# A change to a kernel

A Trainium2 kernel in raw Bass. Each change is traced through the code before it is run; then its result is given, and at the end why.

## The inputs

From the reference program:

~~~python
kernel_name = 'mk_dlrm_tower_d1_rec_r8_1f33e9'
~~~

The reference program's inputs, by name, type and shape:

~~~text
dense_ctx: float32 [512, 16]
ids: int32 [512, 32]
tbl_0: float32 [1250, 16]
tbl_1: float32 [1250, 16]
tbl_2: float32 [1250, 16]
tbl_3: float32 [125000, 16]
tbl_4: float32 [1000, 16]
tbl_5: float32 [125000, 16]
tbl_6: float32 [1000, 16]
tbl_7: float32 [1000, 16]
tbl_8: float32 [1250, 16]
tbl_9: float32 [1000, 16]
tbl_10: float32 [1000, 16]
tbl_11: float32 [125000, 16]
tbl_12: float32 [12500, 16]
tbl_13: float32 [125000, 16]
tbl_14: float32 [1000, 16]
tbl_15: float32 [1000, 16]
tbl_16: float32 [12500, 16]
tbl_17: float32 [1250, 16]
tbl_18: float32 [1250, 16]
tbl_19: float32 [1250, 16]
tbl_20: float32 [1000, 16]
tbl_21: float32 [12500, 16]
tbl_22: float32 [12500, 16]
tbl_23: float32 [1250, 16]
tbl_24: float32 [125000, 16]
tbl_25: float32 [12500, 16]
tbl_26: float32 [125000, 16]
tbl_27: float32 [1250, 16]
tbl_28: float32 [1250, 16]
tbl_29: float32 [12500, 16]
tbl_30: float32 [1250, 16]
tbl_31: float32 [1250, 16]
W_top1: float32 [208, 512]
b_top1: float32 [512]
W_top2: float32 [512, 256]
b_top2: float32 [256]
W_top3: float32 [256, 1]
L0_rec_W0: float32 [32, 32, 64]
L0_rec_W1: float32 [32, 64, 64]
L0_rec_W2: float32 [32, 64, 64]
~~~

## The kernel

This version passes the check below. Parts that the changes do not touch are left out, as marked.

~~~python
from contextlib import ExitStack
import concourse.bass as bass
from concourse import mybir
F32 = mybir.dt.float32
I32 = mybir.dt.int32
ALU = mybir.AluOpType
ACT = mybir.ActivationFunctionType
AX_X = mybir.AxisListType.X
P = 128
BATCH, FIELDS, DIM, HID = 512, 32, 16, 64
CHUNK = 32
N = CHUNK * DIM
PAIR = 2 * N
PAIRS = BATCH // (2 * CHUNK)
STREAMS = 2
MREP = 4
HROWS = P // MREP
TILES = FIELDS // MREP
HHALF = HID // HROWS
L0TILES = FIELDS // 2 // MREP
QUART = 4
GATHERS = 2 * CHUNK // QUART
F_TOP1, F_TOP2 = 512, 256
BLOCKS = [(0, 0, N, 0, GATHERS // 2), (0, N, N, GATHERS // 2, GATHERS // 2)]
BLOCKS += [(pair, 0, PAIR, 0, GATHERS) for pair in range(1, PAIRS)]
LAST = len(BLOCKS) - 1
def stream(b):
    return BLOCKS[b][0] % STREAMS
def turn(b):
    return sum(1 for a in range(b) if stream(a) == stream(b))
BEGUN = [(0, 0), (1, 0), (0, 1), (1, 1), (2, 0), (0, 2), (1, 2), (2, 1),
         (0, 3), (2, 2), (0, 4), (1, 3), (1, 4), (2, 3),
         (0, 5), (2, 4), (0, 6), (1, 5), (1, 6), (2, 5),
         (0, 7), (2, 6), (0, 8), (1, 7), (1, 8), (2, 7), (2, 8)]
INSIDE = {(0, 1): 4, (0, 2): 2}
SPREAD = [(1, 0), (1, 1), (2, 0), (1, 2), (2, 1), (2, 2)]
POOL_TILES = {(1, 0): 0, (1, 1): 2, (2, 0): 1, (2, 1): 3, (1, 2): 3, (2, 2): 3, (1, 3): 3, (1, 4): 3,
              (2, 3): 3, (2, 4): 3, (1, 5): 3, (1, 6): 4, (2, 5): 4, (2, 6): 5, (1, 7): 4, (1, 8): 5,
              (2, 7): 5, (2, 8): 3}
FIRST_GATHERS = 2 * GATHERS
GATHERS_IN = {(1, 1): (8, 2), (2, 0): (5,), (1, 2): (8, 0, 4), (2, 1): (2, 2, 1), (0, 3): (2,),
# ... lines 42 to 44 left out
SPLIT = {8: (3, 3, 2), 7: (3, 2, 2), 6: (3, 3), 5: (3, 2), 4: (2, 2), 3: (3,), 2: (2,)}
SPLIT_LAST = (2, 2, 1)
VTILES = 9
PRING = 4
FRING = 3
RRING = 3
GRING = 4
IN_FLIGHT = 3
FIELDS_ORDER = [0, 1, 6, 2, 3, 7, 4, 5]
def vector_units(step):
    layer, b = step
    if layer == 0:
        if b < 2:
            return [(0, 0, 1), (0, 1, 1), (0, 2, 2), (0, L0TILES, 1)]
        return [(0, 0, L0TILES)]
    units = [(0, t, 2) for t in range(0, TILES, 2)] if step in ((1, 0), (1, 1)) else [(0, 0, 3), (0, 3, 3), (0, 6, 2)]
    t = 0
    for nt in SPLIT[TILES - POOL_TILES[step]] if step != BEGUN[-1] else SPLIT_LAST:
        units.append((1, t, nt))
        t += nt
    assert t == TILES - POOL_TILES[step]
    return units
def pool_units(step):
    layer, b = step
    if layer == 0:
        return [(0, L0TILES)] if b > 1 else []
    return [(1, t) for t in range(TILES - POOL_TILES[step], TILES)]
def tensor_units(step):
    v, p = len(vector_units(step)), len(pool_units(step))
    if step[0] == 0:
        return [("v", u) for u in range(v)] + [("p", u) for u in range(p)]
    order, done, tiles = [], 0, 0
    for u in range(v):
        order.append(("v", u))
        tiles += vector_units(step)[u][2]
        while done < p and tiles >= 3 + 2.5 * done and u < v - 1:
            order.append(("p", done))
            done += 1
        if u == v - 2:
            order += [("p", m) for m in range(done, p)]
    return order
def vector_program():
    program = []
    for step in BEGUN:
        mine = [(step, u) for u in range(len(vector_units(step)))]
        if step in INSIDE:
            at = next(i for i, (outer, u) in enumerate(program)
                      if outer == BEGUN[BEGUN.index(step) - 1] and u == INSIDE[step])
            program[at:at] = mine
        else:
            program += mine
    return program
def tensor_program():
    program = []
    for step in BEGUN:
        mine = [(step, who, u) for who, u in tensor_units(step)]
        if step in INSIDE:
            at = program.index((BEGUN[BEGUN.index(step) - 1], "v", INSIDE[step]))
            program[at:at] = mine
        else:
            program += mine
    for step in SPREAD:
        for g in range(HHALF):
            made = VECTOR[spread_after(step, g) - 1]
            at = program.index((made[0], "v", made[1])) + 1
            while program[at][1] == "spread":
                at += 1
            program.insert(at, (step, "spread", g))
    return program
VECTOR = vector_program()
def vectors_to(step):
    return max(i for i, (of, _) in enumerate(VECTOR) if of == step) + 1
def source(step):
    return step[0] - 1, step[1]
FACTORS = list(dict.fromkeys((step, vector_units(step)[u][0]) for step, u in VECTOR))
FACTOR_USED = [max(i for i, (step, u) in enumerate(VECTOR) if (step, vector_units(step)[u][0]) == entry) + 1
               for entry in FACTORS]
def factor_free(entry):
    e = FACTORS.index(entry)
    return FACTOR_USED[e - FRING] if e >= FRING else 0
def spread_after(step, g):
    return max(factor_free((step, g)), min(vectors_to(source(step)) + 1, VECTOR.index((step, 0))))
TENSOR = tensor_program()
ORDER = sorted(BEGUN, key=lambda step: max(i for i, (of, who, u) in enumerate(TENSOR) if of == step))
POOLS = [(step, u) for step in BEGUN for u in range(len(pool_units(step)))]
POOLS_USED = [(step, u) for step, who, u in TENSOR if who == "p"]
assert VECTOR == [(step, u) for step, who, u in TENSOR if who == "v"]
assert sorted(POOLS) == sorted(POOLS_USED)
def pools_to(step):
    return max([i + 1 for i, (of, _) in enumerate(POOLS) if of == step], default=0)
def pools_used_to(step):
    return max([i + 1 for i, (of, _) in enumerate(POOLS_USED) if of == step], default=0)
SPREADS = [(step, g) for step, who, g in TENSOR if who == "spread"]
COPIED = [step for step in BEGUN if step in SPREAD and pool_units(step)]
def places():
    at, out = 0, []
    for step, u in VECTOR:
        nt = vector_units(step)[u][2]
        if at + nt > VTILES:
            at = 0
        over = [j for j, (first, tiles, _) in enumerate(out) if first < at + nt and at < first + tiles]
        out.append((at, nt, over[-1] + 1 if over else 0))
        at += nt
    return out
PLACES = places()
PLANE = [entry for entry in POOLS if entry[0][0]]
PRODUCT_USED = [POOLS_USED.index(entry) + 1 for entry in PLANE]
COLUMNS = [0]
for _step, _u in VECTOR:
    COLUMNS.append(COLUMNS[-1] + vector_units(_step)[_u][2] * BLOCKS[_step[1]][2])
def sum_places():
    places, due = {}, list(ORDER)
    for i in range(len(VECTOR)):
        while due and vectors_to(due[0]) <= i + 1 and COLUMNS[i + 1] - COLUMNS[vectors_to(due[0])] >= 6 * PAIR:
            places.setdefault(i, []).append(due.pop(0))
    return places, due
SUMS_AFTER, SUMS_LAST = sum_places()
RELU_LAG, SPREAD_LAG, RELAY_LAG, OWN_LEAD = PAIR, PAIR, 9 * PAIR, 2 * PAIR
def scalar_program():
    due = []
    for step in BEGUN:
        due.append((COLUMNS[vectors_to(step)] + RELU_LAG, "relu", step, 0))
        for g in range(HHALF if step[0] else 1):
            free = COLUMNS[factor_free((step, g))]
            if step in SPREAD:
                if step in COPIED and g == 1:
                    due.append((COLUMNS[spread_after(step, g)] + SPREAD_LAG, "copy", step, g))
            elif step[0]:
# ... lines 173 to 177 left out
SCALAR = scalar_program()
PUT = [(step, g) for what, step, g in SCALAR if what == "put"]
assert [step for what, step, g in SCALAR if what == "relu"] == ORDER
assert [step for what, step, g in SCALAR if what == "copy"] == COPIED
def cin_dlrm(nc, table, ids, first_row, unit, w0a, w0b, w0c, w1, w2, wt1, bt1, wt2, bt2, wt3, dense, out):
    with ExitStack() as ctx:
        def sb(name, shape, dt=F32):
            return ctx.enter_context(nc.sbuf_tensor(name, shape, dt))
        def ps(name, shape):
            return ctx.enter_context(nc.psum_tensor(name, shape, F32))
        def sem(name):
            return ctx.enter_context(nc.semaphore(name))
        fields_dram = [nc.dram_tensor(f"fields{b}", (2 * FIELDS, block[2]), F32).ap()
# ... lines 191 to 193 left out
        index = sb("index", [P, PAIRS * GATHERS], I32)
        gathered = sb("gathered", [P, GRING, GATHERS, DIM])
        own = [sb(f"own{s}", [P, PAIR]) for s in range(STREAMS)]
        rotated = [sb(f"rotated{s}", [P, L0TILES, PAIR]) for s in range(STREAMS)]
        opposite = [sb(f"opposite{s}", [P, 2, PAIR // QUART]) for s in range(STREAMS)]
        fields = [sb(f"fields_sb{s}", [P, TILES, PAIR]) for s in range(STREAMS)]
        hidden = [sb(f"hidden{s}", [P, HHALF, PAIR]) for s in range(STREAMS)]
        relu_out = [sb(f"relu_out{n}", [P, N]) for n in range(RRING)]
        vz = sb("vz", [P, VTILES, PAIR])
        pz = sb("pz", [P, PRING, PAIR])
        oz = sb("oz", [P, PAIR // QUART])
        unit_sb = sb("unit_sb", [P, P])
        w0a_sb = sb("w0a_sb", [P, L0TILES * HID])
        w0b_sb = sb("w0b_sb", [P, L0TILES * HID])
        w0c_sb = sb("w0c_sb", [P, MREP, HID])
        w_sb = [sb("w0_sb", [P, L0TILES, HID]),
                sb("w1_sb", [P, HHALF * TILES, HID]), sb("w2_sb", [P, HHALF * TILES, HID])]
        feats = [sb(f"feats{layer}", [P, PAIRS, CHUNK]) for layer in range(3)]
# ... lines 212 to 226 left out
        rows_in = [sem(f"rows_in{b}") for b in range(len(BLOCKS))]
        scratch_in = [[sem(f"scratch_in{s}_{c}") for c in range(2)] for s in range(STREAMS)]
        own_in = [sem(f"own_in{s}") for s in range(STREAMS)]
        rotated_in = [[sem(f"rotated_in{s}_{t}") for t in range(L0TILES)] for s in range(STREAMS)]
        opposite_in = [sem(f"opposite_in{s}") for s in range(STREAMS)]
        fields_in = [[sem(f"fields_in{s}_{t}") for t in range(TILES)] for s in range(STREAMS)]
        w0_in, w0_ready, w1_in, w2_in = sem("w0_in"), sem("w0_ready"), sem("w1_in"), sem("w2_in")
        unit_in = sem("unit_in")
        top_in, stack01_in, stack2_in = sem("top_in"), sem("stack01_in"), sem("stack2_in")
        factor_put, factor_spread, hidden_copied = sem("factor_put"), sem("factor_spread"), sem("hidden_copied")
        vz_ready, vz_used = sem("vz_ready"), sem("vz_used")
        pz_ready, pz_used = sem("pz_ready"), sem("pz_used")
# ... lines 239 to 243 left out
        def factor_of(step, g):
            half = BLOCKS[step[1]][2] // 2
            return factor[FACTORS.index((step, g)) % FRING][:, :, 0:half]
        def acc_of(step, ab):
            return acc[ab * HID:(ab + 1) * HID, ORDER.index(step) % 2, 0:BLOCKS[step[1]][2] // 2]
        def relu_of(step):
            return relu_out[ORDER.index(step) % RRING][:, 0:BLOCKS[step[1]][2] // 2]
        def hidden_of(step, g):
            _, col, cols, _, _ = BLOCKS[step[1]]
            return hidden[stream(step[1])][:, g, col:col + cols]
        def landed(b):
            return 16 * (turn(b) + 1)
        def relay_count(step):
            return 32 * sum(1 for of in BEGUN[:BEGUN.index(step) + 1] if of not in SPREAD and of[0]
                            and stream(of[1]) == stream(step[1]))
        def top1_bank(m):
            return factor[m // 2][:, m % 2, :]
        def top2_bank(m):
            return factor[2][:, m, :]
        block = ctx.enter_context(nc.Block())
        @block.sync
        def _(sp):
            sp.dma_start(ids_sb[:, :], ids).then_inc(ids_in, 16)
            sp.dma_start(first_sb[:, :], first_row).then_inc(ids_in, 16)
            sp.dma_start(w0a_sb[:, :], w0a).then_inc(w0_in, 16)
            sp.dma_start(w0b_sb[:, :], w0b).then_inc(w0_in, 16)
            sp.dma_start(w0c_sb[:, :, :], w0c).then_inc(w0_in, 16)
            sp.dma_start(unit_sb[:, :], unit).then_inc(unit_in, 16)
            sp.dma_start(w_sb[1][:, :, :], w1).then_inc(w1_in, 16)
            sp.dma_start(w_sb[2][:, :, :], w2).then_inc(w2_in, 16)
            sp.dma_start(wt3_sb[:, :], wt3).then_inc(top_in, 16)
            sp.dma_start(bt1_sb[:, :], bt1).then_inc(top_in, 16)
            sp.dma_start(bt2_sb[:, :], bt2).then_inc(top_in, 16)
            def scratch(b):
                pair, _, _, first, rows = BLOCKS[b]
                sp.wait_ge(rows_in[b], 16 * rows)
                for c in range(2):
                    copy = fields_dram[b][c * FIELDS:(c + 1) * FIELDS, :]
                    sp.dma_start(copy.rearrange("m (q x) -> (m q) x", q=QUART),
                                 gathered[:, pair % GRING, first:first + rows, :].rearrange("p b d -> p (b d)")) \
                      .then_inc(scratch_in[stream(b)][c], 16)
            def layer0_operands(b):
                _, col, cols, _, _ = BLOCKS[b]
                span, s = fields_dram[b], stream(b)
                sp.wait_ge(scratch_in[s][0], landed(b))
                if b > 2:
                    before = (0, max(a for a in range(b) if stream(a) == s))
                    sp.wait_ge(vz_ready, vectors_to(before))
                    sp.wait_ge(factor_put, PUT.index((before, 0)) + 1)
                    sp.wait_ge(pz_ready, pools_to(before))
                sp.dma_start(own[s][:, col:col + cols],
                             span[0:FIELDS, None, :].broadcast_to([FIELDS, MREP, cols])).then_inc(own_in[s], 16)
                sp.wait_ge(scratch_in[s][1], landed(b))
                quarter = cols // QUART
                both = bass.AP(span.tensor, span.offset, [[quarter, P], [FIELDS // 2 * cols, 2], [1, quarter]])
                sp.dma_start(opposite[s][:, :, col // QUART:col // QUART + quarter], both) \
                  .then_inc(opposite_in[s], 16)
                sent = [own_in[s], opposite_in[s]]
                for t in range(L0TILES):
                    turned = bass.AP(span.tensor, span.offset + MREP * t * cols,
                                     [[cols, FIELDS], [cols, MREP], [1, cols]])
                    if len(sent) >= IN_FLIGHT:
                        sp.wait_ge(sent[-IN_FLIGHT], landed(b))
                    sp.dma_start(rotated[s][:, t, col:col + cols], turned).then_inc(rotated_in[s][t], 16)
                    sent.append(rotated_in[s][t])
            def field_tiles(b, first=0, end=TILES):
                _, col, cols, _, _ = BLOCKS[b]
                span, s = fields_dram[b], stream(b)
                if b > 2 and first == 0:
                    before = (2, max(a for a in range(b) if stream(a) == s))
                    sp.wait_ge(vz_ready, vectors_to(before))
                    sp.wait_ge(pz_ready, pools_to(before))
                for k in range(first, end):
                    t = FIELDS_ORDER[k]
                    each = bass.AP(span.tensor, span.offset + MREP * t * cols,
                                   [[0, HROWS], [cols, MREP], [1, cols]])
                    if k >= IN_FLIGHT:
                        sp.wait_ge(fields_in[s][FIELDS_ORDER[k - IN_FLIGHT]], landed(b))
                    sp.dma_start(fields[s][:, t, col:col + cols], each).then_inc(fields_in[s][t], 16)
            for b in range(2):
                scratch(b)
                layer0_operands(b)
                field_tiles(b)
            scratch(2)
            layer0_operands(2)
# ... lines 329 to 354 left out
        def _(pool):
            def gather(i):
                pair, j = divmod(i, GATHERS)
                b = next(b for b, (of, _, _, first, rows) in enumerate(BLOCKS)
                         if of == pair and first <= j < first + rows)
                if j == 0 and pair >= GRING:
                    before = max(a for a in range(len(BLOCKS)) if BLOCKS[a][0] == pair - GRING)
                    for c in range(2):
                        pool.wait_ge(scratch_in[stream(before)][c], landed(before))
                nc.gpsimd.indirect_dma_start(
                    gathered[:, pair % GRING, j, :], None, table,
                    bass.IndirectOffsetOnAxis(ap=index[:, i:i + 1], axis=0)).then_inc(rows_in[b], 16)
            def opposite_product(step):
                _, col, cols, _, _ = BLOCKS[step[1]]
                s, quarter = stream(step[1]), cols // QUART
                at = slice(col // QUART, col // QUART + quarter)
                pool.wait_ge(opposite_in[s], landed(step[1]))
                if step[1] > 2:
                    pool.wait_ge(pz_used, pools_used_to((0, step[1] - 1)))
                nc.gpsimd.tensor_tensor(oz[:, 0:quarter], opposite[s][:, 0, at], opposite[s][:, 1, at],
                                        ALU.mult).then_inc(pz_ready, 1)
            def product(step, u):
                _, col, cols, _, _ = BLOCKS[step[1]]
                s = stream(step[1])
                g, t = pool_units(step)[u]
                if step[0] == 1:
                    pool.wait_ge(fields_in[s][t], landed(step[1]))
                if u == 0 and step in SPREAD:
                    pool.wait_ge(hidden_copied, COPIED.index(step) + 1)
                elif u == 0:
                    pool.wait_ge(relayed[s][g], relay_count(step))
                at = PLANE.index((step, u))
                if at >= PRING:
                    pool.wait_ge(pz_used, PRODUCT_USED[at - PRING])
                nc.gpsimd.tensor_tensor(pz[:, at % PRING, 0:cols], fields[s][:, t, col:col + cols],
                                        hidden_of(step, g), ALU.mult).then_inc(pz_ready, 1)
            pool.wait_ge(ids_in, 32)
            nc.gpsimd.tensor_tensor(index[:, :], ids_sb[:, :], first_sb[:, :].broadcast_to([P, PAIRS * GATHERS]),
                                    ALU.add).then_inc(index_ready, 1)
            pool.wait_ge(index_ready, 1)
            for i in range(FIRST_GATHERS):
                gather(i)
            sent = FIRST_GATHERS
            for step, u in POOLS:
                if step in GATHERS_IN:
                    for i in range(sent, sent + GATHERS_IN[step][u]):
                        gather(i)
                    sent += GATHERS_IN[step][u]
                if step[0] == 0:
                    opposite_product(step)
                else:
                    product(step, u)
            assert sent == PAIRS * GATHERS, sent
        @block.vector
        def _(dve):
            dve.wait_ge(w0_in, 48)
            nc.vector.tensor_tensor(w_sb[0][:, :, :].rearrange("p t k -> p (t k)"), w0a_sb[:, :], w0b_sb[:, :],
                                    ALU.add).then_inc(w0_ready, 1)
            def product(i):
                step, u = VECTOR[i]
                layer, b = step
                _, col, cols, _, _ = BLOCKS[b]
                s = stream(b)
                g, t, nt = vector_units(step)[u]
                at, _, free = PLACES[i]
                if free:
                    dve.wait_ge(vz_used, free)
                if layer == 0 and t == L0TILES:
                    quarter = cols // QUART
                    part = slice(col // QUART, col // QUART + quarter)
                    dve.wait_ge(opposite_in[s], landed(b))
                    nc.vector.tensor_tensor(vz[:, at, 0:quarter], opposite[s][:, 0, part], opposite[s][:, 1, part],
                                            ALU.mult).then_inc(vz_ready, 1)
                    return
                if step in SPREAD:
                    dve.wait_ge(factor_spread, SPREADS.index((step, g)) + 1)
                    if g == 1 and step in COPIED:
                        dve.wait_ge(hidden_copied, COPIED.index(step) + 1)
                else:
                    dve.wait_ge(factor_put, PUT.index((step, g)) + 1)
                for tile in range(t, t + nt):
                    if layer == 0:
                        dve.wait_ge(rotated_in[s][tile], landed(b))
                    elif layer == 1 and g == 0:
                        dve.wait_ge(fields_in[s][tile], landed(b))
                src = fields[s] if layer else rotated[s]
                half = cols // 2
                nc.vector.tensor_tensor(vz[:, at:at + nt, 0:cols].rearrange("p t (a n) -> p t a n", n=half),
                                        src[:, t:t + nt, col:col + cols].rearrange("p t (a n) -> p t a n", n=half),
                                        factor_of(step, g)[:, None, :, :].broadcast_to([P, nt, 2, half]),
                                        ALU.mult).then_inc(vz_ready, 1)
            def dim_sums(step):
                layer, b = step
                pair, col, cols, _, _ = BLOCKS[b]
                first, count = col // DIM // 2, cols // DIM // 2
                dve.wait_ge(relu_done, ORDER.index(step) + 1)
                nc.vector.tensor_reduce(feats[layer][:, pair, first:first + count],
                                        relu_of(step).rearrange("p (b d) -> p b d", d=DIM),
                                        op=ALU.add, axis=AX_X).then_inc(sums_done, 1)
            for i in range(len(VECTOR)):
                product(i)
                for done in SUMS_AFTER.get(i, []):
                    dim_sums(done)
            for done in SUMS_LAST:
                dim_sums(done)
        @block.scalar
        def _(act):
            def put_factor(step, g):
                _, col, cols, _, _ = BLOCKS[step[1]]
                s = stream(step[1])
                if factor_free((step, g)):
                    act.wait_ge(vz_ready, factor_free((step, g)))
                if step[0] == 0:
                    act.wait_ge(own_in[s], landed(step[1]))
                    src = own[s][:, col:col + cols]
                else:
                    act.wait_ge(relayed[s][g], relay_count(step))
                    src = hidden_of(step, g)
                nc.scalar.activation(factor_of(step, g), src.rearrange("p (a n) -> p a n", a=2),
                                     ACT.Copy).then_inc(factor_put, 1)
            def copy_hidden(step, g):
                act.wait_ge(factor_spread, SPREADS.index((step, g)) + 1)
                before = source(step)
                if pool_units(before):
                    act.wait_ge(pz_ready, pools_to(before))
                nc.scalar.activation(hidden_of(step, g).rearrange("p (a n) -> p a n", a=2), factor_of(step, g),
                                     ACT.Copy).then_inc(hidden_copied, 1)
            def relu(step):
                n = ORDER.index(step)
# ... lines 484 to 496 left out
            def relay(step):
                _, col, cols, _, _ = BLOCKS[step[1]]
                s = stream(step[1])
                act.wait_ge(relu_done, ORDER.index(step) + 1)
                for g in range(HHALF):
                    for ab in range(2):
                        row, at = ab * HID + g * HROWS, col + ab * cols // 2
                        act.dma_start(hidden[s][:, g, at:at + cols // 2],
                                      relu_of(step)[row:row + HROWS, None, :]
                                      .broadcast_to([HROWS, MREP, cols // 2])).then_inc(relayed[s][g], 16)
            for what, step, g in SCALAR:
                if what == "put":
                    put_factor(step, g)
                elif what == "copy":
                    copy_hidden(step, g)
                else:
                    relu(step)
                    if step[0] < 2 and (step[0] + 1, step[1]) not in SPREAD:
                        relay(step)
            act.wait_ge(top_in, 112)
            for m in range(F_TOP1 // P):
                act.wait_ge(top1_ps, m + 1)
                nc.scalar.activation(top1[:, m, :], top1_bank(m),
                                     ACT.Relu, bias=bt1_sb[:, m:m + 1]).then_inc(top1_done, 1)
# ... lines 521 to 533 left out
        def _(pe):
            def spread(step, g):
                before, half = source(step), BLOCKS[step[1]][2] // 2
                pe.wait_ge(relu_done, ORDER.index(before) + 1)
                if factor_free((step, g)):
                    pe.wait_ge(vz_ready, factor_free((step, g)))
                for ab in range(2):
                    row = ab * HID + g * HROWS
                    last = nc.tensor.matmul(factor_of(step, g)[:, ab, :], unit_sb[row:row + HROWS, :],
                                            relu_of(before)[row:row + HROWS, :], start=True, stop=True)
                last.then_inc(factor_spread, 1)
            def contract(step, who, u, start, stop):
                layer, b = step
                cols = BLOCKS[b][2]
                half, quarter = cols // 2, cols // QUART
                if start and ORDER.index(step) >= 2:
                    pe.wait_ge(relu_done, ORDER.index(step) - 1)
                if who == "v":
                    g, t, nt = vector_units(step)[u]
                    i = VECTOR.index((step, u))
                    pe.wait_ge(vz_ready, i + 1)
                    at = PLACES[i][0]
                    pieces = [(g * TILES + t + j, vz[:, at + j, 0:cols]) for j in range(nt)]
                    quarters = vz[:, at, 0:quarter]
                else:
                    g, t = pool_units(step)[u]
                    pe.wait_ge(pz_ready, POOLS.index((step, u)) + 1)
                    pieces = [(g * TILES + t, pz[:, PLANE.index((step, u)) % PRING, 0:cols])] if layer else []
                    quarters = oz[:, 0:quarter]
                if layer == 0 and t == L0TILES:
                    pieces = []
                    for q in (0, 2, 1, 3):
                        part = slice(q % 2 * quarter, (q % 2 + 1) * quarter)
                        last = nc.tensor.matmul(acc_of(step, q // 2)[:, part], w0c_sb[:, q, :], quarters,
                                                start=False, stop=q % 2 == 1)
                for j, (kt, z) in enumerate(pieces):
                    for ab in range(2):
                        last = nc.tensor.matmul(acc_of(step, ab), w_sb[layer][:, kt, :],
                                                z[:, ab * half:(ab + 1) * half],
                                                start=start and j == 0, stop=stop and j == len(pieces) - 1)
                last.then_inc(vz_used if who == "v" else pz_used, 1)
            pe.wait_ge(w0_ready, 1)
            pe.wait_ge(w1_in, 16)
            pe.wait_ge(w2_in, 16)
            pe.wait_ge(unit_in, 16)
            for at, (step, who, u) in enumerate(TENSOR):
                if who == "spread":
                    spread(step, u)
                else:
                    mine = [k for k, item in enumerate(TENSOR) if item[0] == step and item[1] != "spread"]
                    contract(step, who, u, at == mine[0], at == mine[-1])
            pe.wait_ge(top_in, 112)
            pe.wait_ge(stack01_in, 64)
            pe.wait_ge(vz_ready, len(VECTOR))
            for m in range(F_TOP1 // P):
                nc.tensor.matmul(top1_bank(m), wt1_sb[:, m * P:(m + 1) * P], stack01, start=True, stop=False)
# ... lines 590 to 605 left out
def kernel(**inputs):
# ... lines 607 to 610 left out
    first = np.cumsum([0] + [t.shape[0] for t in tables[:-1]])
    table = np.concatenate([np.asarray(t) for t in tables], axis=0)
    ids = np.array(inputs["ids"]).reshape(PAIRS, QUART, GATHERS, FIELDS)
    ids[0] = ids[0].reshape(2, 2, 2, GATHERS // 2, FIELDS).transpose(0, 2, 1, 3, 4).reshape(ids[0].shape)
    ids = np.ascontiguousarray(ids.transpose(3, 1, 0, 2).reshape(P, PAIRS * GATHERS))
    first_row = np.ascontiguousarray(np.repeat(first.astype(np.int32), QUART)[:, None])
    w0 = np.asarray(inputs["L0_rec_W0"])
    w0a = np.zeros((FIELDS, MREP, L0TILES, HID), w0.dtype)
    w0b = np.zeros((FIELDS, MREP, L0TILES, HID), w0.dtype)
    h = np.arange(FIELDS)
    for r in range(FIELDS // 2):
        w0a[:, r % MREP, r // MREP] = w0[h, (h + r) % FIELDS]
        if r:
            w0b[:, r % MREP, r // MREP] = w0[(h + r) % FIELDS, h]
    w0c = np.zeros((FIELDS, MREP, MREP, HID), w0.dtype)
    for i in range(MREP):
        w0c[:, i, i] = w0[h, (h + FIELDS // 2) % FIELDS]
    unit = np.zeros((HHALF * 2, HROWS, HROWS, MREP), np.float32)
    unit[:, np.arange(HROWS), np.arange(HROWS)] = 1
    def upper(w):
        w = np.asarray(w).reshape(TILES, MREP, HHALF, HROWS, HID).transpose(3, 1, 2, 0, 4)
        return np.ascontiguousarray(w.reshape(P, HHALF * TILES, HID))
    def columns(v, tiles):
        return np.ascontiguousarray(np.asarray(v).reshape(tiles, P).T)
    dense = np.asarray(inputs["dense_ctx"]).reshape(PAIRS, 2, CHUNK, DIM).transpose(3, 1, 0, 2)
    arrays = {
        "table": table, "ids": ids, "first_row": first_row, "unit": unit.reshape(P, P),
        "w0a": w0a.reshape(P, -1), "w0b": w0b.reshape(P, -1),
        "w0c": w0c.reshape(P, MREP, HID),
        "w1": upper(inputs["L0_rec_W1"]), "w2": upper(inputs["L0_rec_W2"]),
        "wt1": np.asarray(inputs["W_top1"]), "bt1": columns(inputs["b_top1"], F_TOP1 // P),
        "wt2": np.asarray(inputs["W_top2"]), "bt2": columns(inputs["b_top2"], F_TOP2 // P),
# ... lines 643 to 647 left out
    args = [nc.dram_tensor(k, v.shape, mybir.dt.from_np(v.dtype), kind="ExternalInput").ap()
            for k, v in arrays.items()]
    out = nc.dram_tensor("out_y", (BATCH, 1), F32, kind="ExternalOutput").ap()
# ... lines 651 to 654 left out
~~~

## The check

Each version is built for the chip and then run in the instruction-level simulator with its race detector on. The run must end, and the outputs must be finite and agree with the reference within bounds. A version can fail by a data race, a semaphore race, a deadlock, NaN or inf, wrong values, a read of memory that it has not written, or a refusal by the build. The simulator fills memory that was never written with NaN and refuses most reads of bytes that still belong to an earlier tile. The race detector takes semaphore waits and drains, with what follows from them, as order. Queue order serves between TensorE's matmuls and transposes, except in the row-tile case below; on another engine it does not order a compute instruction's write after an earlier compute instruction's read, whatever the distance. It also counts as data races, when nothing orders them, two engines on one PSUM bank and 32-partition quadrant, reads included; two matmuls from different row tiles of one tiling mode into one bank and quadrant; and two Pool instructions in which different Q7 cores both read or both write the same 16 partitions, the cores being counted from each operand's start partition. A wait on an engine's compute instruction covers its earlier compute instructions. Most reads of SBUF or PSUM bytes last written under another tensor's name are refused, padding included.

## Change 1, to the kernel above

~~~diff
--- before.py
+++ after.py
@@ -33,6 +33,7 @@
          (0, 5), (2, 4), (0, 6), (1, 5), (1, 6), (2, 5),
          (0, 7), (2, 6), (0, 8), (1, 7), (1, 8), (2, 7), (2, 8)]
 INSIDE = {(0, 1): 4, (0, 2): 2}
+DIRECT = (0, 1)
 SPREAD = [(1, 0), (1, 1), (2, 0), (1, 2), (2, 1), (2, 2)]
 POOL_TILES = {(1, 0): 0, (1, 1): 2, (2, 0): 1, (2, 1): 3, (1, 2): 3, (2, 2): 3, (1, 3): 3, (1, 4): 3,
               (2, 3): 3, (2, 4): 3, (1, 5): 3, (1, 6): 4, (2, 5): 4, (2, 6): 5, (1, 7): 4, (1, 8): 5,
@@ -54,8 +55,8 @@
 def vector_units(step):
     layer, b = step
     if layer == 0:
-        if b < 2:
-            return [(0, 0, 1), (0, 1, 1), (0, 2, 2), (0, L0TILES, 1)]
+        if b in DIRECT:
+            return [(0, t, 1) for t in range(L0TILES + 1)]
         return [(0, 0, L0TILES)]
     units = [(0, t, 2) for t in range(0, TILES, 2)] if step in ((1, 0), (1, 1)) else [(0, 0, 3), (0, 3, 3), (0, 6, 2)]
     t = 0
@@ -67,7 +68,7 @@
 def pool_units(step):
     layer, b = step
     if layer == 0:
-        return [(0, L0TILES)] if b > 1 else []
+        return [(0, L0TILES)] if b not in DIRECT else []
     return [(1, t) for t in range(TILES - POOL_TILES[step], TILES)]
 def tensor_units(step):
     v, p = len(vector_units(step)), len(pool_units(step))
@@ -103,10 +104,11 @@
             program[at:at] = mine
         else:
             program += mine
-    for step in SPREAD:
-        for g in range(HHALF):
-            made = VECTOR[spread_after(step, g) - 1]
-            at = program.index((made[0], "v", made[1])) + 1
+    for step, g in FACTORS:
+        if step in SPREAD or spread_from_gathered(step):
+            after = spread_after(step, g)
+            made = VECTOR[after - 1]
+            at = program.index((made[0], "v", made[1])) + 1 if after else 0
             while program[at][1] == "spread":
                 at += 1
             program.insert(at, (step, "spread", g))
@@ -116,13 +118,29 @@
     return max(i for i, (of, _) in enumerate(VECTOR) if of == step) + 1
 def source(step):
     return step[0] - 1, step[1]
-FACTORS = list(dict.fromkeys((step, vector_units(step)[u][0]) for step, u in VECTOR))
-FACTOR_USED = [max(i for i, (step, u) in enumerate(VECTOR) if (step, vector_units(step)[u][0]) == entry) + 1
+def spread_from_gathered(step):
+    return step[0] == 0 and step[1] in DIRECT
+OWN = L0TILES + 1
+def factor_entry(step, u):
+    g, t, _ = vector_units(step)[u]
+    return step, t if spread_from_gathered(step) else g
+def factor_entries():
+    entries = []
+    for step, u in VECTOR:
+        if u == 0 and spread_from_gathered(step):
+            entries.append((step, OWN))
+        entries.append(factor_entry(step, u))
+    return list(dict.fromkeys(entries))
+FACTORS = factor_entries()
+FACTOR_USED = [max(i for i, (step, u) in enumerate(VECTOR)
+                   if factor_entry(step, u) == entry or entry == (step, OWN) and u == 0) + 1
                for entry in FACTORS]
 def factor_free(entry):
     e = FACTORS.index(entry)
     return FACTOR_USED[e - FRING] if e >= FRING else 0
 def spread_after(step, g):
+    if spread_from_gathered(step):
+        return max(factor_free((step, g)), max(0, VECTOR.index((step, 0)) - 2))
     return max(factor_free((step, g)), min(vectors_to(source(step)) + 1, VECTOR.index((step, 0))))
 TENSOR = tensor_program()
 ORDER = sorted(BEGUN, key=lambda step: max(i for i, (of, who, u) in enumerate(TENSOR) if of == step))
@@ -135,6 +153,7 @@
 def pools_used_to(step):
     return max([i + 1 for i, (of, _) in enumerate(POOLS_USED) if of == step], default=0)
 SPREADS = [(step, g) for step, who, g in TENSOR if who == "spread"]
+SPREAD_WAVES = [(step, g) for step, g in SPREADS if spread_from_gathered(step) and g != L0TILES]
 COPIED = [step for step in BEGUN if step in SPREAD and pool_units(step)]
 def places():
     at, out = 0, []
@@ -166,7 +185,9 @@
         due.append((COLUMNS[vectors_to(step)] + RELU_LAG, "relu", step, 0))
         for g in range(HHALF if step[0] else 1):
             free = COLUMNS[factor_free((step, g))]
-            if step in SPREAD:
+            if spread_from_gathered(step):
+                due.append((COLUMNS[spread_after(step, OWN)], "own", step, 0))
+            elif step in SPREAD:
                 if step in COPIED and g == 1:
                     due.append((COLUMNS[spread_after(step, g)] + SPREAD_LAG, "copy", step, g))
             elif step[0]:
@@ -179,7 +200,7 @@
 PUT = [(step, g) for what, step, g in SCALAR if what == "put"]
 assert [step for what, step, g in SCALAR if what == "relu"] == ORDER
 assert [step for what, step, g in SCALAR if what == "copy"] == COPIED
-def cin_dlrm(nc, table, ids, first_row, unit, w0a, w0b, w0c, w1, w2, wt1, bt1, wt2, bt2, wt3, dense, out):
+def cin_dlrm(nc, table, ids, first_row, unit, turned, across, w0a, w0b, w0c, w1, w2, wt1, bt1, wt2, bt2, wt3, dense, out):
     with ExitStack() as ctx:
         def sb(name, shape, dt=F32):
             return ctx.enter_context(nc.sbuf_tensor(name, shape, dt))
@@ -195,7 +216,7 @@
         gathered = sb("gathered", [P, GRING, GATHERS, DIM])
         own = [sb(f"own{s}", [P, PAIR]) for s in range(STREAMS)]
         rotated = [sb(f"rotated{s}", [P, L0TILES, PAIR]) for s in range(STREAMS)]
-        opposite = [sb(f"opposite{s}", [P, 2, PAIR // QUART]) for s in range(STREAMS)]
+        opposite = [sb(f"opposite{s}", [P, PAIR // QUART]) for s in range(STREAMS)]
         fields = [sb(f"fields_sb{s}", [P, TILES, PAIR]) for s in range(STREAMS)]
         hidden = [sb(f"hidden{s}", [P, HHALF, PAIR]) for s in range(STREAMS)]
         relu_out = [sb(f"relu_out{n}", [P, N]) for n in range(RRING)]
@@ -203,9 +224,11 @@
         pz = sb("pz", [P, PRING, PAIR])
         oz = sb("oz", [P, PAIR // QUART])
         unit_sb = sb("unit_sb", [P, P])
+        turned_sb = sb("turned_sb", [P, L0TILES, P])
+        across_sb = sb("across_sb", [P, P])
         w0a_sb = sb("w0a_sb", [P, L0TILES * HID])
         w0b_sb = sb("w0b_sb", [P, L0TILES * HID])
-        w0c_sb = sb("w0c_sb", [P, MREP, HID])
+        w0c_sb = sb("w0c_sb", [P, QUART, HID])
         w_sb = [sb("w0_sb", [P, L0TILES, HID]),
                 sb("w1_sb", [P, HHALF * TILES, HID]), sb("w2_sb", [P, HHALF * TILES, HID])]
         feats = [sb(f"feats{layer}", [P, PAIRS, CHUNK]) for layer in range(3)]
@@ -232,6 +255,7 @@
         fields_in = [[sem(f"fields_in{s}_{t}") for t in range(TILES)] for s in range(STREAMS)]
         w0_in, w0_ready, w1_in, w2_in = sem("w0_in"), sem("w0_ready"), sem("w1_in"), sem("w2_in")
         unit_in = sem("unit_in")
+        wave_done, own_copied = sem("wave_done"), sem("own_copied")
         top_in, stack01_in, stack2_in = sem("top_in"), sem("stack01_in"), sem("stack2_in")
         factor_put, factor_spread, hidden_copied = sem("factor_put"), sem("factor_spread"), sem("hidden_copied")
         vz_ready, vz_used = sem("vz_ready"), sem("vz_used")
@@ -251,6 +275,11 @@
         def hidden_of(step, g):
             _, col, cols, _, _ = BLOCKS[step[1]]
             return hidden[stream(step[1])][:, g, col:col + cols]
+        def quarter_rows(b):
+            pair, _, _, first, rows = BLOCKS[b]
+            return gathered[:, pair % GRING, first:first + rows, :].rearrange("p b d -> p (b d)")
+        def operands_in(b):
+            return 16 * sum(1 for a in range(b + 1) if a not in DIRECT and stream(a) == stream(b))
         def landed(b):
             return 16 * (turn(b) + 1)
         def relay_count(step):
@@ -265,10 +294,12 @@
         def _(sp):
             sp.dma_start(ids_sb[:, :], ids).then_inc(ids_in, 16)
             sp.dma_start(first_sb[:, :], first_row).then_inc(ids_in, 16)
+            sp.dma_start(unit_sb[:, :], unit).then_inc(unit_in, 16)
+            sp.dma_start(turned_sb[:, :, :], turned).then_inc(unit_in, 16)
+            sp.dma_start(across_sb[:, :], across).then_inc(unit_in, 16)
             sp.dma_start(w0a_sb[:, :], w0a).then_inc(w0_in, 16)
             sp.dma_start(w0b_sb[:, :], w0b).then_inc(w0_in, 16)
             sp.dma_start(w0c_sb[:, :, :], w0c).then_inc(w0_in, 16)
-            sp.dma_start(unit_sb[:, :], unit).then_inc(unit_in, 16)
             sp.dma_start(w_sb[1][:, :, :], w1).then_inc(w1_in, 16)
             sp.dma_start(w_sb[2][:, :, :], w2).then_inc(w2_in, 16)
             sp.dma_start(wt3_sb[:, :], wt3).then_inc(top_in, 16)
@@ -279,8 +310,8 @@
                 sp.wait_ge(rows_in[b], 16 * rows)
                 for c in range(2):
                     copy = fields_dram[b][c * FIELDS:(c + 1) * FIELDS, :]
-                    sp.dma_start(copy.rearrange("m (q x) -> (m q) x", q=QUART),
-                                 gathered[:, pair % GRING, first:first + rows, :].rearrange("p b d -> p (b d)")) \
+                    sp.dma_start(copy.rearrange("m (q x) -> q m x", q=QUART),
+                                 quarter_rows(b)) \
                       .then_inc(scratch_in[stream(b)][c], 16)
             def layer0_operands(b):
                 _, col, cols, _, _ = BLOCKS[b]
@@ -289,21 +320,22 @@
                 if b > 2:
                     before = (0, max(a for a in range(b) if stream(a) == s))
                     sp.wait_ge(vz_ready, vectors_to(before))
-                    sp.wait_ge(factor_put, PUT.index((before, 0)) + 1)
-                    sp.wait_ge(pz_ready, pools_to(before))
+                    if before[1] not in DIRECT:
+                        sp.wait_ge(factor_put, PUT.index((before, 0)) + 1)
+                        sp.wait_ge(pz_ready, pools_to(before))
                 sp.dma_start(own[s][:, col:col + cols],
                              span[0:FIELDS, None, :].broadcast_to([FIELDS, MREP, cols])).then_inc(own_in[s], 16)
                 sp.wait_ge(scratch_in[s][1], landed(b))
                 quarter = cols // QUART
-                both = bass.AP(span.tensor, span.offset, [[quarter, P], [FIELDS // 2 * cols, 2], [1, quarter]])
-                sp.dma_start(opposite[s][:, :, col // QUART:col // QUART + quarter], both) \
-                  .then_inc(opposite_in[s], 16)
+                far = bass.AP(span.tensor, span.offset + FIELDS // 2 * cols,
+                              [[quarter, QUART], [cols, FIELDS], [1, quarter]])
+                sp.dma_start(opposite[s][:, :], far).then_inc(opposite_in[s], 16)
                 sent = [own_in[s], opposite_in[s]]
                 for t in range(L0TILES):
                     turned = bass.AP(span.tensor, span.offset + MREP * t * cols,
                                      [[cols, FIELDS], [cols, MREP], [1, cols]])
                     if len(sent) >= IN_FLIGHT:
-                        sp.wait_ge(sent[-IN_FLIGHT], landed(b))
+                        sp.wait_ge(sent[-IN_FLIGHT], operands_in(b))
                     sp.dma_start(rotated[s][:, t, col:col + cols], turned).then_inc(rotated_in[s][t], 16)
                     sent.append(rotated_in[s][t])
             def field_tiles(b, first=0, end=TILES):
@@ -313,6 +345,9 @@
                     before = (2, max(a for a in range(b) if stream(a) == s))
                     sp.wait_ge(vz_ready, vectors_to(before))
                     sp.wait_ge(pz_ready, pools_to(before))
+                if b in DIRECT:
+                    for c in range(2):
+                        sp.wait_ge(scratch_in[s][c], landed(b))
                 for k in range(first, end):
                     t = FIELDS_ORDER[k]
                     each = bass.AP(span.tensor, span.offset + MREP * t * cols,
@@ -320,9 +355,8 @@
                     if k >= IN_FLIGHT:
                         sp.wait_ge(fields_in[s][FIELDS_ORDER[k - IN_FLIGHT]], landed(b))
                     sp.dma_start(fields[s][:, t, col:col + cols], each).then_inc(fields_in[s][t], 16)
-            for b in range(2):
+            for b in DIRECT:
                 scratch(b)
-                layer0_operands(b)
                 field_tiles(b)
             scratch(2)
             layer0_operands(2)
@@ -361,17 +395,20 @@
                     before = max(a for a in range(len(BLOCKS)) if BLOCKS[a][0] == pair - GRING)
                     for c in range(2):
                         pool.wait_ge(scratch_in[stream(before)][c], landed(before))
+                    if before in DIRECT:
+                        pool.wait_ge(vz_ready, vectors_to((0, before)))
+                    else:
+                        pool.wait_ge(pz_ready, pools_to((0, before)))
                 nc.gpsimd.indirect_dma_start(
                     gathered[:, pair % GRING, j, :], None, table,
                     bass.IndirectOffsetOnAxis(ap=index[:, i:i + 1], axis=0)).then_inc(rows_in[b], 16)
             def opposite_product(step):
                 _, col, cols, _, _ = BLOCKS[step[1]]
                 s, quarter = stream(step[1]), cols // QUART
-                at = slice(col // QUART, col // QUART + quarter)
-                pool.wait_ge(opposite_in[s], landed(step[1]))
+                pool.wait_ge(opposite_in[s], operands_in(step[1]))
                 if step[1] > 2:
                     pool.wait_ge(pz_used, pools_used_to((0, step[1] - 1)))
-                nc.gpsimd.tensor_tensor(oz[:, 0:quarter], opposite[s][:, 0, at], opposite[s][:, 1, at],
+                nc.gpsimd.tensor_tensor(oz[:, 0:quarter], quarter_rows(step[1]), opposite[s][:, :],
                                         ALU.mult).then_inc(pz_ready, 1)
             def product(step, u):
                 _, col, cols, _, _ = BLOCKS[step[1]]
@@ -419,12 +456,8 @@
                 at, _, free = PLACES[i]
                 if free:
                     dve.wait_ge(vz_used, free)
-                if layer == 0 and t == L0TILES:
-                    quarter = cols // QUART
-                    part = slice(col // QUART, col // QUART + quarter)
-                    dve.wait_ge(opposite_in[s], landed(b))
-                    nc.vector.tensor_tensor(vz[:, at, 0:quarter], opposite[s][:, 0, part], opposite[s][:, 1, part],
-                                            ALU.mult).then_inc(vz_ready, 1)
+                if spread_from_gathered(step):
+                    direct_product(step, t, at)
                     return
                 if step in SPREAD:
                     dve.wait_ge(factor_spread, SPREADS.index((step, g)) + 1)
@@ -434,7 +467,7 @@
                     dve.wait_ge(factor_put, PUT.index((step, g)) + 1)
                 for tile in range(t, t + nt):
                     if layer == 0:
-                        dve.wait_ge(rotated_in[s][tile], landed(b))
+                        dve.wait_ge(rotated_in[s][tile], operands_in(b))
                     elif layer == 1 and g == 0:
                         dve.wait_ge(fields_in[s][tile], landed(b))
                 src = fields[s] if layer else rotated[s]
@@ -443,6 +476,18 @@
                                         src[:, t:t + nt, col:col + cols].rearrange("p t (a n) -> p t a n", n=half),
                                         factor_of(step, g)[:, None, :, :].broadcast_to([P, nt, 2, half]),
                                         ALU.mult).then_inc(vz_ready, 1)
+            def direct_product(step, t, at):
+                _, col, cols, _, _ = BLOCKS[step[1]]
+                half, quarter = cols // 2, cols // QUART
+                dve.wait_ge(factor_spread, SPREADS.index((step, t)) + 1)
+                if t == L0TILES:
+                    nc.vector.tensor_tensor(vz[:, at, 0:quarter], quarter_rows(step[1]),
+                                            factor_of(step, t)[:, 0, 0:quarter], ALU.mult).then_inc(vz_ready, 1)
+                    return
+                dve.wait_ge(own_copied, DIRECT.index(step[1]) + 1)
+                nc.vector.tensor_tensor(vz[:, at, 0:cols].rearrange("p (a n) -> p a n", n=half),
+                                        own[stream(step[1])][:, col:col + cols].rearrange("p (a n) -> p a n", n=half),
+                                        factor_of(step, t), ALU.mult).then_inc(vz_ready, 1)
             def dim_sums(step):
                 layer, b = step
                 pair, col, cols, _, _ = BLOCKS[b]
@@ -465,13 +510,18 @@
                 if factor_free((step, g)):
                     act.wait_ge(vz_ready, factor_free((step, g)))
                 if step[0] == 0:
-                    act.wait_ge(own_in[s], landed(step[1]))
+                    act.wait_ge(own_in[s], operands_in(step[1]))
                     src = own[s][:, col:col + cols]
                 else:
                     act.wait_ge(relayed[s][g], relay_count(step))
                     src = hidden_of(step, g)
                 nc.scalar.activation(factor_of(step, g), src.rearrange("p (a n) -> p a n", a=2),
                                      ACT.Copy).then_inc(factor_put, 1)
+            def copy_own(step):
+                _, col, cols, _, _ = BLOCKS[step[1]]
+                act.wait_ge(factor_spread, SPREADS.index((step, OWN)) + 1)
+                nc.scalar.activation(own[stream(step[1])][:, col:col + cols].rearrange("p (a n) -> p a n", a=2),
+                                     factor_of(step, OWN), ACT.Copy).then_inc(own_copied, 1)
             def copy_hidden(step, g):
                 act.wait_ge(factor_spread, SPREADS.index((step, g)) + 1)
                 before = source(step)
@@ -507,6 +557,8 @@
             for what, step, g in SCALAR:
                 if what == "put":
                     put_factor(step, g)
+                elif what == "own":
+                    copy_own(step)
                 elif what == "copy":
                     copy_hidden(step, g)
                 else:
@@ -542,6 +594,26 @@
                     last = nc.tensor.matmul(factor_of(step, g)[:, ab, :], unit_sb[row:row + HROWS, :],
                                             relu_of(before)[row:row + HROWS, :], start=True, stop=True)
                 last.then_inc(factor_spread, 1)
+            def spread_gathered(step, g):
+                b = step[1]
+                rows, quarter = quarter_rows(b), BLOCKS[b][2] // QUART
+                if factor_free((step, g)):
+                    pe.wait_ge(vz_ready, factor_free((step, g)))
+                if g == L0TILES:
+                    nc.tensor.matmul(factor_of(step, g)[:, 0, 0:quarter], across_sb[:, :], rows,
+                                     start=True, stop=True).then_inc(factor_spread, 1)
+                    return
+                pe.wait_ge(rows_in[b], 16 * BLOCKS[b][4])
+                for wave in range(2):
+                    if wave:
+                        pe.wait_ge(wave_done, SPREAD_WAVES.index((step, g)) + 1)
+                    for ab in range(2):
+                        q = 2 * ab + wave
+                        row = slice(q * FIELDS, (q + 1) * FIELDS)
+                        by = unit_sb[row, :] if g == OWN else turned_sb[row, g, :]
+                        last = nc.tensor.matmul(factor_of(step, g)[:, ab, wave * quarter:(wave + 1) * quarter],
+                                                by, rows[row, :], start=True, stop=True)
+                    last.then_inc(factor_spread if wave else wave_done, 1)
             def contract(step, who, u, start, stop):
                 layer, b = step
                 cols = BLOCKS[b][2]
@@ -572,12 +644,14 @@
                                                 z[:, ab * half:(ab + 1) * half],
                                                 start=start and j == 0, stop=stop and j == len(pieces) - 1)
                 last.then_inc(vz_used if who == "v" else pz_used, 1)
+            pe.wait_ge(unit_in, 48)
             pe.wait_ge(w0_ready, 1)
             pe.wait_ge(w1_in, 16)
             pe.wait_ge(w2_in, 16)
-            pe.wait_ge(unit_in, 16)
             for at, (step, who, u) in enumerate(TENSOR):
-                if who == "spread":
+                if who == "spread" and spread_from_gathered(step):
+                    spread_gathered(step, u)
+                elif who == "spread":
                     spread(step, u)
                 else:
                     mine = [k for k, item in enumerate(TENSOR) if item[0] == step and item[1] != "spread"]
@@ -612,8 +686,8 @@
     table = np.concatenate([np.asarray(t) for t in tables], axis=0)
     ids = np.array(inputs["ids"]).reshape(PAIRS, QUART, GATHERS, FIELDS)
     ids[0] = ids[0].reshape(2, 2, 2, GATHERS // 2, FIELDS).transpose(0, 2, 1, 3, 4).reshape(ids[0].shape)
-    ids = np.ascontiguousarray(ids.transpose(3, 1, 0, 2).reshape(P, PAIRS * GATHERS))
-    first_row = np.ascontiguousarray(np.repeat(first.astype(np.int32), QUART)[:, None])
+    ids = np.ascontiguousarray(ids.transpose(1, 3, 0, 2).reshape(P, PAIRS * GATHERS))
+    first_row = np.ascontiguousarray(np.tile(first.astype(np.int32), QUART)[:, None])
     w0 = np.asarray(inputs["L0_rec_W0"])
     w0a = np.zeros((FIELDS, MREP, L0TILES, HID), w0.dtype)
     w0b = np.zeros((FIELDS, MREP, L0TILES, HID), w0.dtype)
@@ -622,11 +696,17 @@
         w0a[:, r % MREP, r // MREP] = w0[h, (h + r) % FIELDS]
         if r:
             w0b[:, r % MREP, r // MREP] = w0[(h + r) % FIELDS, h]
-    w0c = np.zeros((FIELDS, MREP, MREP, HID), w0.dtype)
-    for i in range(MREP):
-        w0c[:, i, i] = w0[h, (h + FIELDS // 2) % FIELDS]
+    w0c = np.zeros((QUART, FIELDS, QUART, HID), w0.dtype)
+    for i in range(QUART):
+        w0c[i, :, i] = w0[h, (h + FIELDS // 2) % FIELDS]
     unit = np.zeros((HHALF * 2, HROWS, HROWS, MREP), np.float32)
     unit[:, np.arange(HROWS), np.arange(HROWS)] = 1
+    turned = np.zeros((QUART, FIELDS, L0TILES, FIELDS, MREP), np.float32)
+    across = np.zeros((QUART, FIELDS, QUART, FIELDS), np.float32)
+    for r in range(FIELDS // 2):
+        turned[:, (h + r) % FIELDS, r // MREP, h, r % MREP] = 1
+    for i in range(QUART):
+        across[i, (h + FIELDS // 2) % FIELDS, i, h] = 1
     def upper(w):
         w = np.asarray(w).reshape(TILES, MREP, HHALF, HROWS, HID).transpose(3, 1, 2, 0, 4)
         return np.ascontiguousarray(w.reshape(P, HHALF * TILES, HID))
@@ -635,8 +715,9 @@
     dense = np.asarray(inputs["dense_ctx"]).reshape(PAIRS, 2, CHUNK, DIM).transpose(3, 1, 0, 2)
     arrays = {
         "table": table, "ids": ids, "first_row": first_row, "unit": unit.reshape(P, P),
+        "turned": turned.reshape(P, L0TILES, P), "across": across.reshape(P, P),
         "w0a": w0a.reshape(P, -1), "w0b": w0b.reshape(P, -1),
-        "w0c": w0c.reshape(P, MREP, HID),
+        "w0c": w0c.reshape(P, QUART, HID),
         "w1": upper(inputs["L0_rec_W1"]), "w2": upper(inputs["L0_rec_W2"]),
         "wt1": np.asarray(inputs["W_top1"]), "bt1": columns(inputs["b_top1"], F_TOP1 // P),
         "wt2": np.asarray(inputs["W_top2"]), "bt2": columns(inputs["b_top2"], F_TOP2 // P),
~~~

### Trace

1. Hunks in order.
- `DIRECT = (0, 1)`; layer-0 units of blocks 0 and 1 become five single tiles; Pool units only for other blocks.
- `tensor_program` inserts spreads over `FACTORS`; new `OWN`, `factor_entry`, `SPREAD_WAVES`; an "own" entry in `SCALAR`.
- New arguments and SBUF `turned_sb`, `across_sb`; `opposite` loses a dimension; new semaphores `wave_done`, `own_copied`.
- `unit_in` rises to 48; scratch layout becomes "q m x"; operand DMAs only for blocks 2 and up, counted by `operands_in`.
- Gather waits gain `vz_ready` or `pz_ready`; the Pool opposite product reads `quarter_rows`.
- DVE `direct_product`, ACT `copy_own`, PE `spread_gathered`.
- Host: ids, first row, `w0c`, `turned`, `across`.

2. Program lists. `L0TILES` = 4, `OWN` = 5. `VECTOR`: 0-4 (0,0); 5-8 (1,0) g0; 9-13 (0,1); 14-16 (1,0) g1; 17-18 (1,1); 19 (0,2); 20-23 (1,1). `FACTORS`: e0 own, e1-e5 tiles 0-4 of block 0; e6 (1,0) g0; e7 own, e8-e12 tiles of block 1; e13 (1,0) g1; e14 (1,1) g0; e15 (0,2); e16 (1,1) g1.
`FACTOR_USED` for e0-e13 is 1,1,2,3,4,5,9,10,10,11,12,13,14,17. So `factor_free` for e3-e16 is 1,1,2,3,4,5,9,10,10,11,12,13,14,17. Every name is defined before `TENSOR = tensor_program()`.

3. Does a PE spread wait for a product that needs a later spread? `spread_after`: e0-e2 0; e3, e4 1; e5 2; e6 5; e7, e8 7; e9 9; e10, e11 10; e12 11; e13 12; e14 15; e16 17. The PE runs e0 e1 e2 v0 e3 e4 v1 e5 v2 v3 v4 e6 v5 v6 e7 e8 v7 v8 e9 v9 and so on. Contract v(n-1) has already waited for `vz_ready` n, at least the slot's count. Product 3 needs e4, already issued after v0; product 4 needs e5, after v1; product 9 needs e8, after v6. No cycle on this side.

4. ACT order. Widths keep `COLUMNS[5]` = 5N, [7] = 9N, [14] = 18N, [17] = 26N. The dues are own (0,0) at 0, relu (0,0) at 7N, own (0,1) at 9N, relu (0,1) at 20N, relu (1,0) at 28N. Spread e6 needs relu (0,0), which needs only v4; own (0,1) needs e7, which follows e6. The copy for (1,1) ties with relu (1,0) at 28N, but e16 needs only relu (0,1), and the relu only v16, so either order runs. `put` (0,2) waits for `vz_ready` 14 and block 2's own DMA, neither behind relu (0,1). From e16 on, the three entries back are the former ones, so later dues and the `COPIED` assertion see the former numbers. Part of `scalar_program` is left out; nothing printed contradicts this order.

5. PSUM banks in a spread. Wave 0 writes q=0 into bank `ab` 0 and q=2 into bank 1; wave 1 writes q=1 and q=3 into the same banks and quadrants from other row tiles. Could they overlap? `pe.wait_ge(wave_done, SPREAD_WAVES.index((step, g)) + 1)` stands between, and `wave_done` sits on q=2, whose completion covers q=0, since the Trainium skill states that matmuls complete in program order. The second `start=True` clears bits, not the quarter already written, as the skill's PSUM page says; nothing accumulates there.

6. Slot reuse. e3 overwrites e0's slot after `vz_ready` 1. Who read e0? ACT, in `copy_own`. Product 0 waits for `own_copied` 1 and for `factor_spread` 2, so `vz_ready` 1 carries the ACT read. e4 needs product 0 (e1), e5 product 1 (e2). The across matmul is full-array into slot 2 after e2's readers. e7, in slot 1, waits for 4, the reader of e4. The three factor tensors take six banks and the accumulators are separate.

7. The across spread has no `rows_in` wait. Are its rows present? The own spread of the same block ran earlier on the PE and waited `16 * BLOCKS[b][4]` = 128, the full total of 8 gathers. DVE's direct read of `quarter_rows` follows `factor_spread` of that matmul.

8. Values. Partition is now q*32+f through `transpose(1, 3, 0, 2)` and `np.tile`. `unit` gives out[h*4+i] = x[h]; `turned` gives x[(h+4t+i)%32]; the product fits `w0a`'s row (h, r%4), tile r//4. Column q = 2*ab+wave lands in half ab, quarter `wave`, right. `across` gives x[(h+16)%32] in the same quarter, multiplied by x[h]; `w0c[i, :, i]` selects quarter i's rows. For other blocks `far` starts at row 16 and reads q, f, x in the same partition order, up to row 47 of 64, after both scratch waits. Each product takes at most one PSUM input.

9. DRAM write: `copy.rearrange("m (q x) -> q m x")` is [4, 32, x] against [128, x], in matching order. The own load already pairs [128, cols] with a three-dimensional side, so differing dimension counts are accepted.

10. Semaphore counts after removing `layer0_operands(0)` and `(1)`. `operands_in(2)` = 16 on stream 1, `operands_in(3)` = 16 on stream 0: own, opposite and rotated count only the remaining DMAs. `scratch_in` still gets blocks 0 and 1, so `landed(1)` = 32; the new waits in `field_tiles` replace those removed. Block 1's scratch is issued only after those waits, so the counts do not mix. `scratch_in` of block 1 is still awaited before the field DMAs of block 1, and `field_tiles(1)` itself waits for `fields_in` from its fourth tile on.

11. `own[0]` at b=3: the SP waits `vz_ready` 14, whose products follow `own_copied` 2; `opposite[0]` and `rotated[0]` have no earlier user. The skipped `PUT.index` would not exist for block 1.

12. Gather ring. Pair 4 (i=64, in (0,3)) waits `scratch_in` 32 and `vz_ready` 14, which covers the PE and DVE reads of pair 0. Pair 5 (i=80) waits Pool's own (0,2), earlier on its queue. Would pair 6 or 7 wait for a Pool product not yet issued? i=96 needs (0,3) and i=112 needs (0,4); from 66, reaching 112 before (0,4) takes 46 gathers in (2,2)'s three units, against printed shares of at most 8. Part of `GATHERS_IN` is unseen.
The opposite product reads `quarter_rows` after `opposite_in`, which follows SP's `rows_in` wait.

13. `vz` ring. `places()` recomputes overlaps with the new units, and the assertion that tensor order equals `VECTOR` still holds. Relu source reads: (1,0) g1 now spreads after v11, while the relu reusing that buffer is ORDER index 3, (0,2), after v19 on the PE. Part of relu is unseen.

14. Space: `turned_sb` 2048 + `across_sb` 512 bytes, less 2 x 1024 from `opposite`: 512 bytes more. The full total cannot be formed. Arguments and `arrays` agree in order. `unit_in` 48 matches three DMAs.

15. No fault follows from the printed lines. The riskiest new access is wave 1 into wave 0's banks, closed by the `wave_done` wait; next is reuse of the own slot, closed by `own_copied` before product 0. Residual doubt lies in unseen lines and the space total. The forecast is a pass.

Verdict before the run: it passes the check (chance of passing: 86 in 100).

### Result

The version passed the check. It also gave the right result on a Trainium2 chip.

## Why change 1 passed

A near version failed with a data race:

~~~text
RaceCondition: Single-core race (core 0)
READ(fields0) without proper synchronization with prior op WRITE(fields0) that updates scratch_in0_0 to 16, but this READ only waited on scratch_in0_0 >= 0. Both are SDMA packets (numbered per (queue, engine) ring, over the whole run, in the order their producers registered them): prior is packets on HWDGE queue of SP (qSPDynamicHW) engines 0,1,2,3 (#13 on engine 0); current is packets on HWDGE queue of SP (qSPDynamicHW) engines 0,1,2,3,4,5,6,7,8,9,10,11,12,13,14,15 (#15 on engine 0): the two DMAs spray these bytes over their engines differently (or the simulator does not know which engine mov [cut]
[cut]
~~~

From that version to this one:

~~~diff
--- before.py
+++ after.py
@@ -346,4 +346,7 @@
                     sp.wait_ge(vz_ready, vectors_to(before))
                     sp.wait_ge(pz_ready, pools_to(before))
+                if b in DIRECT:
+                    for c in range(2):
+                        sp.wait_ge(scratch_in[s][c], landed(b))
                 for k in range(first, end):
                     t = FIELDS_ORDER[k]
~~~

Blocks 0 and 1 no longer call `layer0_operands`. That call held `sp.wait_ge(scratch_in[s][0], landed(b))` and the same wait on `[1]`. In the old kernel these also ordered the reads of `fields_dram[b]` in `field_tiles(b)`, which ran next on SP. This version puts them back in `field_tiles`: `if b in DIRECT:` waits both semaphores to `landed(b)`, 16 for block 0 and 32 for block 1. Block 1's scratch writes are issued only after block 0's waits, so the shared counts cannot mix.

The near version differs by those three lines alone. Its message names the missing wait: the read of `fields0` waited on `scratch_in0_0 >= 0`, while the write would raise it to 16. The write's "q m x" side has a slowest dimension of 4, which agrees with engines 0 to 3; the read uses 0 to 15. Both went through SP's queue. The deciding rule is the Trainium skill's on DMA: two DMAs through the same engine or queue are not ordered; only the full completion count shows that the data landed. The near version on a chip: not run.

The waves that share PSUM banks are ordered by `wave_done`.

The trace in hindsight. The forecast was right. Step 10 decided it: "the new waits in `field_tiles` replace those removed".

False steps:
- Step 2, "17-18 (1,1); 19 (0,2); 20-23 (1,1)": `(0,2)` sits inside `(2,0)`, so 17-22 are (1,1), 23-24 (2,0), 25 (0,2). Then e15 is (1,1) g1, e16 (2,0) g0, e17 (0,2).
- Step 3, "e16 17": e15 is 15, e16 18.
- Step 4, the copy "ties with relu (1,0) at 28N": it is due at 23N. `put` (0,2) "waits for `vz_ready` 14": 21. That count takes in (1,1) products, which need e14 and so relu (0,1); "neither behind relu (0,1)" is false too.
- Step 13, "ORDER index 3, (0,2), after v19": it is (1,1), after v22.

The conclusions survive these. Steps 4, 12 and 13 leaned partly on left-out lines. The pass settles the doubts about unseen lines and space for this build.

To carry over. When a change removes a block of DMAs, list the waits that stood in it and find which later DMA on that queue relied on them. Queue order does not stand in for a completion wait between a DRAM write and the DMA that reads it back.
